# A change to a kernel

A Trainium2 kernel in raw Bass. Each change is traced through the code before it is run; then its result is given, and at the end why.

## The inputs

From the reference program:

~~~python
kernel_name = 'mk_xattn_ffn_d1_seqx_r4_8b2873'
~~~

The reference program's inputs, by name, type and shape:

~~~text
x: float32 [32, 128, 256]
ctx_768: float32 [32, 128, 192]
L0_xattn_Wq: float32 [256, 256]
L0_xattn_bq: float32 [256]
L0_xattn_Wk: float32 [192, 256]
L0_xattn_bk: float32 [256]
L0_xattn_Wv: float32 [192, 256]
L0_xattn_bv: float32 [256]
L0_xattn_Wo: float32 [256, 256]
L0_xattn_bo: float32 [256]
L0_ffn_clip_x: float32 [1]
L0_ffn_clip_down: float32 [1]
L0_ffn_w_gate: float32 [704, 256]
L0_ffn_w_up: float32 [704, 256]
L0_ffn_w_down: float32 [256, 704]
~~~

## The kernel

This version passes the check below. Parts that the changes do not touch are left out, as marked.

~~~python
import math
from contextlib import ExitStack
import concourse.bass as bass
from concourse import mybir
F32 = mybir.dt.float32
BF16 = mybir.dt.bfloat16
I16 = mybir.dt.int16
ALU = mybir.AluOpType
ACT = mybir.ActivationFunctionType
AX = mybir.AxisListType
P = 128
B, S, C = 32, 128, 256
# ... lines 13 to 16 left out
M6 = 6
LASTM = I - 5 * P
KC = C // P
# ... lines 20 to 25 left out
G = 4
GT = G * P
NG = B // G
LATE = B - 1
BEGIN, END = -6, B - 1
class Ix:
    def __init__(self, c, i=None, n=B):
# ... lines 33 to 42 left out
    def count(self, per=1, more=1):
# ... lines 44 to 55 left out
def wait(eng, sem, value):
    if not isinstance(value, int) or value > 0:
        eng.wait_ge(sem, value)
# ... lines 59 to 61 left out
def xattn_ffn(nc, x, ctxT, Wq, Wk, Wv, Wo, vectors, w_gate, w_up, w_down, consts, out):
    with ExitStack() as stack:
        def sb(name, shape, dt=F32):
            return stack.enter_context(nc.sbuf_tensor(name, shape, dt))
# ... lines 66 to 69 left out
        X = sb("X", [P, B, C])
        consts_sb = sb("consts_sb", [P, P + 4])
        ident = consts_sb[:, 0:P]
        headmask = consts_sb[:, P:P + 4]
        evenodd = sb("evenodd", [P, 2])
        own_rows = sb("own_rows", [P, 2])
        spare_row = sb("spare_row", [P, KC, 2])
        ident_bf = sb("ident_bf", [P, P], BF16)
        ones = sb("ones", [P, P])
        vectors_sb = sb("vectors_sb", [P, 2 + KC + C])
# ... lines 80 to 82 left out
        clip_exp = sb("clip_exp", [P, 2])
        sigq = sb("sigq", [P, 2])
        minus_half = sb("minus_half", [P, 1])
        Z = sb("Z", [P, B, C])
        ZMAX = sb("ZMAX", [P, B])
        down_diag = sb("down_diag", [P, KC, P])
        wdmax = sb("wdmax", [P, KC, 3])
        wgT = sb("wgT", [P, KC, M6 * P], BF16)
        wuT = sb("wuT", [P, KC, M6 * P], BF16)
        wdT = sb("wdT", [P, M6, C], BF16)
        wd5 = sb("wd5", [P, 2, C], BF16)
        wscale = sb("wscale", [P, 3, M6])
        winv = sb("winv", [P, 3, M6])
        small = sb("small", [P, 16])
        round_sb = sb("round_sb", [P, 2])
        eps_sb = sb("eps_sb", [P, 1])
# ... lines 99 to 117 stand in the diff
            "dve_hq dve_y dve_xr dve_xqT dve_res xqT_in "
            "pool_clip act_exp act_neg act_km act_xt act_v act_q act_misc act_w16 act_wT act_xr act_silu act_silu5 "
            "act_up act_h1 act_xqT "
            "pool_init pool_less1 pool_less2 pool_eps1 pool_rs1 pool_ka xh_done pool_bo pool_attn pool_eps2 pool_rs2 z_done "
            "pool_h pool_y pool_xc "
            "pe_small pe_wT pe_xqT pe_gate pe_up pe_shared pe_y").split()}
        with ExitStack() as phase_a:
            def sba(name, shape, dt=F32):
                return phase_a.enter_context(nc.sbuf_tensor(name, shape, dt))
            ctx = [sba(f"ctx{k}", [P, 2, S]) for k in range(2)]
            wq = sba("wq", [P, KC, C])
            wk = sba("wk", [P, 2, C])
            wv = sba("wv", [P, 2, C])
            wo = sba("wo", [P, KC, C])
            stats1 = sba("stats1", [P, 6])
            stats2 = sba("stats2", [P, 6])
# ... lines 134 to 155 left out
            wg_f = sba("wg_f", [P, M6, C])
            wu_f = sba("wu_f", [P, M6, C])
            wg_i = sba("wg_i", [P, M6, C], I16)
            wu_i = sba("wu_i", [P, M6, C], I16)
            wg_q = sba("wg_q", [P, M6, C], BF16)
            wu_q = sba("wu_q", [P, M6, C], BF16)
        Hb = sb("Hb", [P, NG, 5, GT])
        Hb5 = sb("Hb5", [P, NG // 2, GT])
        with ExitStack() as phase_b:
            def sbb(name, shape, dt=F32):
                return phase_b.enter_context(nc.sbuf_tensor(name, shape, dt))
            wd_f = sbb("wd_f", [P, KC, M6 * P])
            wd_i = sbb("wd_i", [P, KC, M6 * P], I16)
            wd_q = sbb("wd_q", [P, KC, M6 * P], BF16)
            xs16 = [sbb(f"xs16{k}", [P, G, C], I16) for k in range(2)]
            xs = [sbb(f"xs{k}", [P, KC, G, P], BF16) for k in range(2)]
            xqT = [sbb(f"xqT{k}", [P, KC, GT], BF16) for k in range(4)]
            upc = [sbb(f"upc{k}", [P, GT]) for k in range(3)]
        h16 = [sb(f"h16{k}", [P, 5, GT], I16) for k in range(2)]
        h165 = sb("h165", [P, GT], I16)
        hq = [sb(f"hq{k}", [P, 5, GT], BF16) for k in range(2)]
        hq5 = [sb(f"hq5{k}", [P, GT], BF16) for k in range(2)]
        y = [[sb(f"y{k}{h}", [P, 2, C]) for h in range(2)] for k in range(2)]
        TENANTS = {
            "A": [("T0", 0, "act_neg", 4, 1), ("PV", -1, "dve_o", 1, 1)],
            "B": [("T1", 0, "act_neg", 4, 2), ("K", 2, "act_km", 2, 2)],
# ... lines 182 to 184 left out
        BANK_M, BANK_XT, BANK_WO, BANK_SPARE = [ps_s[:, k, :] for k in range(4)]
# ... lines 186 to 194 left out
        def down_load(eng):
            wd = w_down.rearrange("(k p) i -> p k i", p=P)
            eng.dma_start(wd_f[:, :, 0:I], wd).then_inc(s["wd_in"], 16)
            eng.dma_start(wd_f[:, :, I:I + LASTM], wd[:, :, 5 * P:I]).then_inc(s["wd_in"], 16)
        WEIGHT_CHUNKS = [[(kind, m) for m in ms] for kind in range(3) for ms in ((0, 1, 2, 3), (4, 5))]
        def turned(n):
            bank, emptied, count = ((BANK_XT, "dve_max", B), (BANK_SPARE, "dve_max", B),
                                    (BANK_C[:, :], "dve_neg", 2), (BANK_D[:, :], "dve_neg", 2),
                                    (BANK_M, "dve_o", B - 1), (BANK_SPARE, "act_wT", 2))[n]
            return bank.bitcast(BF16), emptied, count
# ... lines 205 to 213 left out
        STRIPS = [bank[:, :] for bank in ps_g]
# ... lines 215 to 217 left out
        def up_read(i):
            g, m = divmod(i, 5)
            if m in GP[g % 2]:
                return "act_up", gp_count(g) + GP[g % 2].index(m) + 1
            return "dve_h", 5 * g - gp_count(g) + OWN[g % 2].index(m) + 1
        def multiplied(g, m):
            if m in GP[g % 2]:
                return "pool_h", gp_count(g) + GP[g % 2].index(m) + 1
            return "dve_h", 5 * g - gp_count(g) + OWN[g % 2].index(m) + 1
        def one(ap):
            return ap.rearrange("p (o t) -> p o t", o=1)
        def hidden(g, m):
            return Hb[:, g, m, :] if m < 5 else Hb5[:, g // 2, :]
        def group(ap, g):
            return ap[:, G * g:G * (g + 1), :]
# ... lines 233 to 239 left out
        def _(eng):
            def load_x(b):
                wait(eng, s[f"x{b.par}_in"], (b - 2).pair_count(16, 16))
                eng.dma_start(b.of(X), b.rows(x).rearrange("o t c -> t o c")).then_inc(s[f"x{b.par}_in"], 16)
            def load_wo():
                rows = Wo.rearrange("(c k v e d) n -> c e v d k n", c=2, k=2, v=2, e=2)
                for c in range(2):
                    for e in range(2):
                        for v in range(2):
                            at = 64 * c + 32 * e + 16 * v
                            eng.dma_start(wo[at:at + 16, :, :], rows[c, e, v]).then_inc(s["wo_in"], 16)
            def load_ctx(b):
                wait(eng, s["pe_v"], (b - 2).count())
                src = b.rows(ctxT)
                eng.dma_start(ctx[b.par][:, 0:1, :], src[:, 0:P, :].rearrange("o c t -> c o t")) \
                   .then_inc(s[f"ctx{b.par}_in"], 16)
                eng.dma_start(ctx[b.par][0:CK2, 1:2, :], src[:, P:CK, :].rearrange("o c t -> c o t")) \
                   .then_inc(s[f"ctx{b.par}_in"], 16)
            def step(b):
# ... lines 259 to 264 left out
                if b.i is None and b.c == 0:
                    gate_or_up_load(eng, w_up, wu_f, "wu_in")
# ... lines 267 to 276 left out
            gate_or_up_load(eng, w_gate, wg_f, "wg_in")
            load_x(Ix(5))
            batch_steps(step)
            for g in range(1, NG):
                eng.wait_ge(s["pool_xc"], g)
                if g > 1:
                    eng.wait_ge(s["xqT_in"], 16 * (g - 1))
                if g >= 4:
                    eng.wait_ge(s["pe_up"], 5 * (g - 3))
                    eng.wait_ge(s["pe_shared"], (g - 4) // 2 + 1)
                eng.dma_start_transpose(xqT[g % 4][:, :, :].rearrange("p k (t r) -> p (k t) r", r=P),
                                        xs[g % 2][:, :, :, :].rearrange("p k t r -> p (k t r)")) \
                   .then_inc(s["xqT_in"], 16)
            for g in range(NG):
                for half in range(2):
                    if (g, half) == (NG - 1, 1):
                        break
                    added = "dve_res" if half or g == NG - 1 else "pool_y"
# ... lines 295 to 306 stand in the diff
                for _ in range(times):
                    eng.matmul(bank[:, :], stationary, moving, start=True, stop=True)
            eng.wait_ge(s["pool_init"], 2)
            keep_busy(BANK_A, ones[:, :], vaug[0][:, :, :].rearrange("p h d -> p (h d)"), 2)
            keep_busy(BANK_A[:, 0:P], ones[:, :], ones[:, :], 1)
            eng.wait_ge(s["consts_in"], 16)
            eng.wait_ge(s["dve_init"], 2)
            def tenant(b, name, bank):
                chain = TENANTS[bank]
                at, step = [t[0] for t in chain].index(name), b
                while True:
                    at -= 1
                    if at < 0:
                        at, step = len(chain) - 1, step - 1
                        if step.i is None and step.c < BEGIN:
# ... lines 322 to 327 left out
            def project_keys(b):
# ... lines 329 to 331 left out
                tenant(b, "K", "B")
                if n.i is None and n.c == 0:
                    eng.wait_ge(s["wk_in"], 32)
# ... lines 335 to 341 left out
            def project_queries(b):
# ... lines 343 to 346 left out
                if n.i is None and n.c == 0:
                    eng.wait_ge(s["wq_in"], 16)
# ... lines 349 to 354 left out
            def project_values(b):
# ... lines 356 to 359 left out
                if n.i is None and n.c == 0:
                    eng.wait_ge(s["wv_in"], 32)
# ... lines 362 to 364 left out
            def turn_rows(b, bank=BANK_XT):
# ... lines 366 to 369 left out
                for c in range(KC):
                    mm = eng.transpose(bank[:, c * P:(c + 1) * P], xh[n.par][:, c * P:(c + 1) * P], ident[:, :])
                mm.then_inc(s["pe_xt"], 1)
            def project_out(m, bank=BANK_WO):
                if not m.there():
                    return
                if m.i is None and m.c == 0:
                    eng.wait_ge(s["wo_in"], 128)
                wait(eng, s["dve_at"], m.count())
                for k in range(KC):
                    mm = eng.matmul(bank[:, 0:C], attnT[:, k, :], wo[:, k, :],
                                    start=(k == 0), stop=(k == KC - 1))
                mm.then_inc(s["pe_wo"], 1)
            def scores(b):
# ... lines 384 to 392 left out
                for c in range(KC):
                    for w in range(4):
                        rows = slice(32 * w, 32 * w + 32)
                        mm = eng.matmul(ps_s[:, w, 2 * c * P:2 * (c + 1) * P], qT[b.par][rows, c, :],
# ... lines 397 to 407 left out
            def shifted_scores(b):
# ... lines 409 to 414 left out
                for w, bank in enumerate("ABCD"):
                    tenant(b, f"T{w}", bank)
                for c in range(KC):
                    for e in range(2):
                        for w, bank in enumerate(STRIPS):
                            rows, j = slice(32 * w, 32 * w + 32), 2 * c + e
                            mm = eng.matmul(bank[:, j * P:(j + 1) * P], ka[b.par][rows, c, e, :], qa[rows, c, e, :],
# ... lines 422 to 432 left out
            def weigh_tiles(m, tiles, bank):
                strips = bank.rearrange("p (k n v t) -> p k v n t", k=2, n=4, v=2)
# ... lines 435 to 440 left out
            def turn_weights(n):
                kind = WEIGHT_CHUNKS[n][0][0]
                eng.wait_ge(s["dve_wq"], kind + 1)
                bank, emptied, count = turned(n)
                eng.wait_ge(s[emptied], count)
                for at, (kind, m) in enumerate(WEIGHT_CHUNKS[n]):
                    for k in range(KC):
                        src = wd_q[:, k, m * P:(m + 1) * P] if kind == 2 \
                            else (wg_q, wu_q)[kind][:, m, k * P:(k + 1) * P]
                        mm = eng.transpose(bank[:, (at * KC + k) * P:(at * KC + k + 1) * P], src, ident_bf[:, :])
                mm.then_inc(s["pe_wT"], 1)
            def spread_down_scale():
                eng.wait_ge(s["dve_wscale"], 4)
                for k in range(KC):
                    mm = eng.matmul(ps_t[1][:, k * P:(k + 1) * P], ones[:, :], down_diag[:, k, :],
# ... lines 456 to 505 left out
            batch_steps(step)
            last_batches()
            def keep_busy_between(bank, w, times):
                keep_busy(bank, w[:, 1, 0:P], w[:, 0:2, 0:C], times)
            keep_busy_between(BANK_A, wg_q, 8)
            eng.wait_ge(s["act_wT"], 5)
            spread_max(eng, 1)
            keep_busy_between(BANK_A, wg_q, 6)
            def turn_x(tiles):
                bank = (ps_o if tiles[0] == 0 else BANK_C[:, :]).bitcast(BF16)
                eng.wait_ge(s["dve_xc"], 1 + tiles[0] // 2)
                for k in range(KC):
                    for t in tiles:
                        mm = eng.transpose(bank[:, k * GT + t * P:k * GT + (t + 1) * P],
                                           xs[0][:, k, t, :], ident_bf[:, :])
                mm.then_inc(s["pe_xqT"], 1)
# ... lines 522 to 534 stand in the diff
                mm.then_inc(s["pe_up"], 1)
            def shared_gate_up(g):
                wait(eng, s["act_silu5"], g // 2)
                wait(eng, s["dve_hs"], g // 2)
                cols = slice(5 * P, I)
                for even_gate in (True, False):
                    for k in range(KC):
                        for half in range(2):
                            rows = slice(LASTM * half, LASTM * half + LASTM)
                            gates = (half == 0) == even_gate
                            mm = eng.matmul(ps_t[0 if gates else 1][rows, :], (wgT if gates else wuT)[:, k, cols],
                                            xqT[(g - 1 + half) % 4][:, k, :], start=(k == 0), stop=(k == KC - 1))
                mm.then_inc(s["pe_shared"], 1)
            turn_x((0, 1))
            turn_x((2, 3))
            eng.wait_ge(s["act_wT"], 6)
            for g in range(NG):
                if g == 0:
                    eng.wait_ge(s["act_xqT"], 1)
                    eng.wait_ge(s["dve_xqT"], 1)
                else:
                    eng.wait_ge(s["xqT_in"], 16 * g)
                for m in range(5):
                    gate_up(g, m)
                    if m == 0 and g % 2:
                        shared_gate_up(g)
            eng.wait_ge(s["act_silu5"], NG // 2)
            keep_busy_between(BANK_C, wgT, 10)
            eng.wait_ge(s["dve_hs"], NG // 2)
            spread_down_scale()
            keep_busy_between(BANK_C, wgT, 5)
            spread_max(eng, 2)
            keep_busy_between(BANK_C, wgT, 6)
            eng.wait_ge(s["act_misc"], 2)
# ... lines 569 to 575 stand in the diff
                        to = bank[:, t * C:(t + 1) * C]
                        if (g, half, t) == (NG - 1, 1, 1):
                            eng.wait_ge(s["dve_y"], 2 * NG - 3)
                            to = ps_gate[0][:, 0:C]
                        for m in range(5):
                            eng.matmul(to, hq[g % 2][:, m, tok], wdT[:, m, :], start=(m == 0), stop=False)
                        mm = eng.matmul(to, hq5[g // 2 % 2][:, tok], wd5[:, g % 2, :], start=False, stop=True)
                        if t == 1 or (g, half) == (NG - 1, 1):
                            mm.then_inc(s["pe_y"], 1)
        @block.scalar
        def _(eng):
            for dst, src, landed in ((consts_sb[:, :], consts, "consts_in"),
                                     (wk[:, 0, :], Wk[0:P, :], "wk_in"),
                                     (wk[0:CK2 + 1, 1, :], Wk[P:CK + 1, :], "wk_in"),
                                     (wq[:, :, :], Wq.rearrange("(k p) n -> p k n", p=P), "wq_in"),
                                     (vectors_sb[:, :], vectors, "vectors_in")):
                eng.dma_start(dst, src).then_inc(s[landed], 16)
            eng.wait_ge(s["pool_init"], 3)
            eng.activation(small[:, 9:10], eps_sb[:, :], ACT.Exp)
            eng.dma_start(wv[:, 0, :], Wv[0:P, :]).then_inc(s["wv_in"], 16)
            eng.dma_start(wv[0:CK2 + 1, 1, :], Wv[P:CK + 1, :]).then_inc(s["wv_in"], 16)
            def negative(b, w):
                if b.there():
                    wait(eng, s["pe_st"], b.count())
                    wait(eng, s["pe_pv"], (b - 2).count())
                    eng.activation(pT[b.par][:, w, :], STRIPS[w], ACT.Relu, scale=-1.0).then_inc(s["act_neg"], 1)
            def exps(b, half):
                if b.there():
                    tiles = pT[b.par][:, 2 * half:2 * half + 2, :]
                    wait(eng, s["act_neg"], b.count(4, 2 * half + 2))
                    eng.activation(tiles, tiles, ACT.Exp, scale=-1.0).then_inc(s["act_exp"], 1)
            def halves(bank):
                return bank[:, 0:C].rearrange("p (k t) -> p k t", k=KC)
            def queries(n):
                wait(eng, s["pe_q"], n.count())
                if n.i is None and n.c == 0:
                    eng.wait_ge(s["vectors_in"], 16)
# ... lines 613 to 617 left out
            def values(b):
# ... lines 619 to 622 left out
                eng.copy(vaug[b.par][:, :, 0:D], BANK_D[:, 0:C].rearrange("p (h d) -> p h d", h=H)) \
                   .then_inc(s["act_v"], 1)
            def keys(n):
# ... lines 626 to 629 left out
                for e in range(2):
                    eng.activation(km[n.par][:, :, e, :], halves(BANK_B), ACT.Copy, scale=evenodd[:, e:e + 1]) \
                       .then_inc(s["act_km"], 1)
            def rows(n, bank=BANK_XT):
                wait(eng, s["pe_xt"], n.count())
                wait(eng, s["pe_q"], (n - 1).count())
                eng.copy(xhT[:, :, :], halves(bank)).then_inc(s["act_xt"], 1)
# ... lines 637 to 654 left out
            def scale_weights(kind, at):
                eng.wait_ge(s["dve_wscale"], kind + 1)
                src, dst = ((wg_f, wg_i), (wu_f, wu_i), (wd_f, wd_i))[kind]
                if kind == 2:
                    act = eng.activation(dst[:, at // 3, :], src[:, at // 3, :], ACT.Copy,
                                         scale=winv[:, kind, at // 3:at // 3 + 1])
                else:
                    for m in range(at, at + 3):
                        act = eng.activation(dst[:, m, :], src[:, m, :], ACT.Copy, scale=winv[:, kind, m:m + 1])
                if at == 3:
                    act.then_inc(s["act_w16"], 1)
            def copy_weights(n):
# ... lines 667 to 669 left out
                src = turned(n)[0][:, 0:chunks * C]
                if kind == 2:
                    dst, src = wdT[:, m:m + chunks, :], src.rearrange("p (m c) -> p m c", m=chunks)
                    eng.copy(dst, src).then_inc(s["act_wT"], 1)
                else:
                    dst = (wgT, wuT)[kind][:, :, m * P:(m + chunks) * P]
                    eng.copy(dst.rearrange("p k (m i) -> p k m i", m=chunks),
                             src.rearrange("p (m k i) -> p k m i", m=chunks, k=KC)).then_inc(s["act_wT"], 1)
            def steps(b):
                step(b)
                if b.i is None and b.c == 2:
                    eng.activation(clip_exp[:, :], clip_sb[:, :], ACT.Exp, scale=-1.0).then_inc(s["act_misc"], 1)
            def last_batches():
# ... lines 683 to 691 left out
                eng.activation(small[:, 8:9], round_sb[:, 0:1], ACT.Silu)
# ... lines 693 to 696 left out
                eng.copy(wd5[0:LASTM, 0, :], wdT[0:LASTM, 5, :])
                eng.copy(wd5[LASTM:, 1, :], wdT[LASTM:, 5, :]).then_inc(s["act_misc"], 1)
            batch_steps(steps)
            last_batches()
            def round_x(g):
                if g == 0:
                    eng.activation(xs16[0][:, 0:2, :], Z[:, 0:2, :], ACT.Copy, scale=small[:, 3:4]) \
                       .then_inc(s["act_xr"], 1)
                    eng.wait_ge(s["pe_xqT"], 1)
                    eng.copy(xqT[0][:, :, 0:2 * P], ps_o.bitcast(BF16).rearrange("p (k t) -> p k t", k=KC)[:, :, 0:2 * P]) \
                       .then_inc(s["act_xqT"], 1)
                elif g < NG:
                    if g == 2:
                        eng.wait_ge(s["dve_xc"], 2)
                    wait(eng, s["pool_xc"], g - 2)
                    eng.activation(xs16[g % 2][:, :, :], group(Z, g), ACT.Copy, scale=small[:, 3:4]) \
                       .then_inc(s["act_xr"], 1)
            def silu(g, m):
                i = 5 * g + m
                eng.wait_ge(s["pe_gate"], 5 * g + m + 1)
                eng.activation(hidden(g, m), ps_gate[i % 2][:, :], ACT.Silu, scale=gate_scale[:, m:m + 1]) \
                   .then_inc(s["act_silu"], 1)
                if m in GP[g % 2]:
                    nth = gp_count(g) + GP[g % 2].index(m)
# ... lines 721 to 727 stand in the diff
            eng.wait_ge(s["dve_scales"], 2)
            for g in range(NG):
                silu(g, 0)
                if g % 2:
                    round_x(g + 2)
                    eng.wait_ge(s["pe_shared"], g // 2 + 1)
                    eng.activation(hidden(g, 5), ps_t[0][:, :], ACT.Silu, scale=gate_scale[:, 5:6]) \
                       .then_inc(s["act_silu5"], 1)
                silu(g, 1)
                if g % 2 == 0:
                    round_x(g + 2)
                silu(g, 2)
                silu(g, 3)
                silu(g, 4)
# ... lines 742 to 757 stand in the diff
            fills = [(ones[:, :], 1.0), (vaug[0][:, :, :], 1.0), (eps_sb[:, :], EPS), (minus_half[:, :], -0.5),
                     (vaug[1][:, :, :], 1.0), (round_sb[:, 0:1], ROUND), (round_sb[:, 1:2], 0.0), (HMAX[:, :, :], 0.0), (wd5[:, :, :], 0.0),
                     (shifts[:, :], 0.0)]
            for dst, value in fills:
                eng.memset(dst, value).then_inc(s["pool_init"], 1)
            eng.wait_ge(s["pool_init"], NINIT)
            def spare_keys(n):
                wait(eng, s["act_km"], n.count(2, 2))
                wait(eng, s["pe_st"], (n - 2).count())
                row = spare_row[:, :, :].rearrange("p c (e o) -> p c e o", o=1).broadcast_to([P, KC, 2, S])
                eng.tensor_tensor(ka[n.par][:, :, :, :], km[n.par][:, :, :, :], row, ALU.add).then_inc(s["pool_ka"], 1)
            def clip(b):
                if b.there():
                    tiles = pT[b.par][:, 0:2, :]
                    wait(eng, s["act_exp"], b.count(2, 1))
                    eng.tensor_scalar(tiles, tiles, 2.0, FLOOR, ALU.min, ALU.max).then_inc(s["pool_clip"], 1)
            def step(b):
                n, m = b + 3, b - 4
                if b.c < B:
                    clip(b - 1)
                own_n = n.there() and (n.i is not None or n.c > 0)
                own_m = m.there() and (m.i is not None or m.c < B - 2)
                if n.there():
                    wait(eng, s["dve_mv1"], n.count())
                    eng.tensor_tensor(vareps1[:, :], mv1[n.par][:, 1:2], eps_sb[:, :], ALU.add) \
# ... lines 783 to 787 left out
                if m.there():
                    wait(eng, s["dve_mv2"], m.count())
                    eng.tensor_tensor(vareps2[:, :], mv2[m.par][:, 1:2], eps_sb[:, :], ALU.add) \
# ... lines 791 to 796 left out
                if divided.there() and (b.i is not None or b.c < B + 1):
                    wait(eng, s["dve_rc"], divided.count())
                    wait(eng, s["dve_at"], (divided - 1).count())
                    inv = rc[:, :].rearrange("p (h o) -> p h o", o=1).broadcast_to([P, H, D])
                    eng.tensor_tensor(attn[:, :, :], o32[:, :, 0:D], inv, ALU.mult).then_inc(s["pool_attn"], 1)
# ... lines 802 to 811 left out
                if own_n:
# ... lines 813 to 815 left out
                    eng.tensor_scalar(xh[n.par][:, :], X[:, n.c, :], less1[:, 0:1], rstd1[:, 0:1],
                                      ALU.add, ALU.mult).then_inc(s["xh_done"], 1)
                if own_m:
                    wait(eng, s["pool_rs2"], m.count())
                    wait(eng, s["pool_less2"], m.count())
                    eng.tensor_scalar(Z[:, m.c, :], X[:, m.c, :], less2[:, 0:1], rstd2[:, 0:1],
                                      ALU.add, ALU.mult).then_inc(s["z_done"], 1)
                if n.there():
                    if n.i is None and n.c == 0:
                        eng.wait_ge(s["vectors_in"], 16)
                        eng.wait_ge(s["xh_done"], 1)
                    eng.tensor_tensor(n.of(X), n.of(X), bo_sb[:, :, :], ALU.add).then_inc(s["pool_bo"], 1)
# ... lines 828 to 832 left out
            for b in range(LATE, B + 2):
                step(Ix(b))
            for m, vareps, rstd in ((B - 2, vareps2, rstd2), (B - 1, vareps1, rstd1)):
                eng.wait_ge(s["dve_mv2"], m + 1)
                eng.tensor_tensor(vareps[:, :], mv2[m % 2][:, 1:2], eps_sb[:, :], ALU.add).then_inc(s["pool_eps2"], 1)
                eng.wait_ge(s["pool_eps2"], m + 1)
                if m == B - 2:
                    eng.wait_ge(s["z_done"], m)
                eng.tensor_tensor(rstd[:, :], vareps[:, :], minus_half[:, :], ALU.pow).then_inc(s["pool_rs2"], 1)
            def clip_x(g):
                if g < NG:
# ... lines 844 to 852 left out
            for g in range(NG):
                if g % 2:
                    clip_x(g + 2)
                for nth, m in enumerate(GP[g % 2], gp_count(g)):
                    eng.wait_ge(s["act_silu"], 5 * g + m + 1)
                    eng.wait_ge(s["act_up"], nth + 1)
                    eng.tensor_tensor(hidden(g, m), hidden(g, m), upc[nth % 3][:, :], ALU.mult).then_inc(s["pool_h"], 1)
                    if m == 1 and g % 2 == 0:
                        clip_x(g + 2)
            for g in range(NG - 1):
                eng.wait_ge(s["dve_y"], 2 * g + 1)
                yb = y[g % 2][0][:, :, :]
                eng.tensor_tensor(yb, yb, X[:, G * g:G * g + 2, :], ALU.add).then_inc(s["pool_y"], 1)
        @block.vector
        def _(eng):
            for k in range(2):
                eng.memset(ctx[k][CK2:CK2 + 1, 1, :], 1.0).then_inc(s["dve_init"], 1)
            def row_max(b):
                if b.there():
                    wait(eng, s["pe_s"], b.count())
                    eng.tensor_reduce(mx[:, :, :], ps_s[:, :, :].rearrange("p w (j t) -> p w j t", j=4),
                                      AX.X, ALU.max).then_inc(s["dve_max"], 1)
            def clamp_max(b):
                if b.there():
# ... lines 877 to 880 left out
                    to = shifts[:, 16:].rearrange("p (e w r) -> p w r e", e=2, w=4)[:, :, 0:KC, :]
                    eng.tensor_scalar(to, mx[:, :, :].rearrange("p w (c e) -> p w c e", c=KC), CLAMP, LOW - CLAMP,
                                      ALU.min, ALU.max).then_inc(s["dve_m"], 1)
            def shifted_rows(b):
                if b.there():
# ... lines 886 to 890 left out
                    for e in range(2):
                        shift = BANK_M[:, e * P:(e + 1) * P].rearrange("p (o t) -> p o t", o=1).broadcast_to([P, KC, P])
                        rows = eng.scalar_tensor_tensor(out=qa[:, :, e, :], in0=qT[b.par][:, :, :],
                                                        scalar=own_rows[:, e:e + 1], in1=shift,
                                                        op0=ALU.mult, op1=ALU.add)
# ... lines 896 to 911 left out
            small_step = chained("dve_small")
            def weight_max(kind, m):
                if m == 0:
                    landed, count = (("wg_in", 48), ("wu_in", 48), ("wd_in", 32))[kind]
                    eng.wait_ge(s[landed], count)
                if kind == 2:
                    to, w = wdmax[:, m // 3, m % 3:m % 3 + 1], wd_f[:, m // 3, m % 3 * C:(m % 3 + 1) * C]
                else:
                    to, w = wscale[:, kind, m:m + 1], (wg_f, wu_f)[kind][:, m, :]
                largest_of_rows = eng.tensor_reduce(to, w, AX.X, ALU.max, apply_absolute_value=True)
# ... lines 922 to 926 left out
                rows = KC if kind == 2 else M6
                sc, inv = wscale[:, kind, 0:rows], winv[:, kind, 0:rows]
                if kind == 2:
                    weight_step(eng.tensor_reduce(sc, wdmax[:, :, :], AX.X, ALU.max))
                weight_step(eng.tensor_scalar(sc, sc, 1.0 / QMAX, None, ALU.mult))
                eng.reciprocal(inv, sc).then_inc(s["dve_wscale"], 1)
                if kind == 2:
                    for k in range(KC):
                        diag = eng.tensor_scalar(down_diag[:, k, :], ident[:, :], wscale[:, 2, k:k + 1],
                                                 None, ALU.mult)
                    diag.then_inc(s["dve_wscale"], 1)
            def turn_heads(m, bank=BANK_A[:, :]):
# ... lines 939 to 942 left out
                eng.transpose(o32[:, :, :].rearrange("p h r -> p (h r)"), bank).then_inc(s["dve_o"], 1)
                wait(eng, s["dve_o"], m.count())
                eng.reciprocal(rc[:, :], o32[:, :, D]).then_inc(s["dve_rc"], 1)
# ... lines 946 to 952 left out
            def normalise(to, rows, mv, rstd, finished):
                eng.tensor_scalar(to, rows, mv[:, 0:1], rstd[:, 0:1], ALU.subtract, ALU.mult) \
                   .then_inc(s[finished], 1)
            def step(b):
# ... lines 957 to 962 left out
                if (n - 1).there():
                    eng.bn_aggr(mv1[(n - 1).par][:, :], stats1[:, :]).then_inc(s["dve_mv1"], 1)
                    if n.i is None and n.c == 1:
                        eng.wait_ge(s["consts_in"], 16)
                        eng.tensor_tensor(evenodd[:, :], headmask[:, 0:2], headmask[:, 2:4], ALU.add) \
                           .then_inc(s["dve_init"], 1)
                        for e in range(2):
                            row = 16 * (1 - e)
                            spare = ident[:, :].rearrange("p (w r) -> p r w", w=4)[:, row:row + KC, :]
                            eng.tensor_reduce(spare_row[:, :, e], spare, AX.X, ALU.add).then_inc(s["dve_init"], 1)
                        eng.wait_ge(s["dve_init"], 5)
                        eng.tensor_scalar(own_rows[:, :], evenodd[:, :], D ** 0.5, None, ALU.mult)
                        eng.tensor_scalar(spare_row[:, :, :], spare_row[:, :, :], -1.0, None, ALU.mult) \
                           .then_inc(s["dve_init"], 1)
                        eng.wait_ge(s["pool_rs1"], 1)
                        normalise(xh[0][:, :], X[:, 0, :], mv1[0], rstd1, "xh_done")
# ... lines 979 to 989 left out
                if m.there():
                    wait(eng, s["pe_wo"], m.count())
                    wait(eng, s["pool_bo"], m.count())
                    xb = m.of(X)
                    eng.tensor_tensor(xb, BANK_WO[:, 0:C].rearrange("p (o c) -> p o c", o=1), xb, ALU.add) \
# ... lines 995 to 1000 left out
                if (b - 5).there():
                    wait(eng, s["z_done"], (b - 5).count())
                    eng.tensor_reduce((b - 5).of(ZMAX), (b - 5).of(Z), AX.X, ALU.max,
                                      apply_absolute_value=True).then_inc(s["dve_zmax"], 1)
                if m.there():
                    eng.bn_stats(stats2[:, :].rearrange("p (o c) -> p o c", o=1), m.of(X)).then_inc(s["dve_st2"], 1)
                if n.there():
                    eng.bn_stats(stats1[:, :].rearrange("p (o c) -> p o c", o=1), n.of(X)).then_inc(s["dve_st1"], 1)
            def whole_weights(n):
                eng.wait_ge(s["act_w16"], n + 1)
                src, dst = ((wg_i, wg_q), (wu_i, wu_q), (wd_i, wd_q))[n]
                eng.tensor_copy(dst[:, :, :], src[:, :, :]).then_inc(s["dve_wq"], 1)
            def steps(b):
# ... lines 1014 to 1019 left out
                if b.i is None and b.c == 3:
                    eng.tensor_copy(ident_bf[:, :], ident[:, :]).then_inc(s["dve_init"], 1)
                    eng.wait_ge(s["act_misc"], 1)
                    small_step(eng.tensor_scalar(clip_exp[:, :], clip_exp[:, :], 1.0, None, ALU.add))
                    small_step(eng.reciprocal(sigq[:, :], clip_exp[:, :]))
                    small_step(eng.tensor_scalar(sigq[:, :], sigq[:, :], 1.0 / QMAX, None, ALU.mult))
            def residual(m, bank):
                wait(eng, s["pe_wo"], m.count())
                wait(eng, s["pool_bo"], m.count())
                xb = m.of(X)
                eng.tensor_tensor(xb, bank[:, 0:C].rearrange("p (o c) -> p o c", o=1), xb, ALU.add) \
                   .then_inc(s["dve_x1"], 1)
            def statistics(m):
                eng.wait_ge(s["dve_x1"], m.count())
                eng.wait_ge(s["dve_mv2"], (m - 1).count())
                eng.bn_stats(stats2[:, :].rearrange("p (o c) -> p o c", o=1), m.of(X)).then_inc(s["dve_st2"], 1)
            def moments(m):
                eng.wait_ge(s["dve_st2"], m.count())
                eng.wait_ge(s["z_done"], min(m.c - 1, B - 2))
                eng.wait_ge(s["pool_eps2"], m.c - 1)
                eng.bn_aggr(mv2[m.par][:, :], stats2[:, :]).then_inc(s["dve_mv2"], 1)
            def largest_z(m, n=1):
                eng.tensor_reduce(ZMAX[:, m.c:m.c + n], Z[:, m.c:m.c + n, :], AX.X, ALU.max,
                                  apply_absolute_value=True).then_inc(s["dve_zmax"], 1)
            def last_batches():
# ... lines 1045 to 1064 left out
                for half in range(2):
                    heads, cols = slice(8 * half, 8 * half + 8), slice(C * half, C * half + C)
                    k = slice(half, half + 1)
# ... lines 1068 to 1071 left out
                    eng.reciprocal(late_rc[:, heads], late_o[:, heads, D]).then_inc(s["dve_rc"], 1)
                    eng.wait_ge(s["dve_rc"], b.count(1, 1 + half))
                    inv = late_rc[:, heads].rearrange("p (h o) -> p h o", o=1).broadcast_to([P, 8, D])
                    eng.tensor_tensor(late_attn[:, heads, :], late_o[:, heads, 0:D], inv, ALU.mult) \
# ... lines 1076 to 1090 left out
                for m, rstd in ((b - 1, rstd2), (b, rstd1)):
                    eng.wait_ge(s["pool_rs2"], m.count())
                    normalise(Z[:, m.c, :], X[:, m.c, :], mv2[m.par], rstd, "z_done")
                eng.wait_ge(s["z_done"], B)
# ... lines 1095 to 1097 left out
            eng.wait_ge(s["dve_zmax"], B - 3)
            small_step(eng.tensor_reduce(small[:, 0:1], ZMAX[:, :], AX.X, ALU.max))
            eng.tensor_scalar(spread_diag[:, :], ident[:, :], small[:, 0:1], None, ALU.mult).then_inc(s["dve_part"], 1)
            eng.wait_ge(s["pe_small"], 1)
            small_step(eng.tensor_reduce(small[:, 1:2], ps_o[:, 256:256 + P], AX.X, ALU.max))
            small_step(eng.tensor_scalar(small[:, 2:3], small[:, 1:2], sigq[:, 0:1], None, ALU.mult))
            eng.reciprocal(small[:, 3:4], small[:, 2:3]).then_inc(s["dve_scales"], 1)
            def clip_first_x():
                eng.wait_ge(s["dve_scales"], 1)
                eng.tensor_scalar(xs16[0][:, 2:4, :], Z[:, 2:4, :], small[:, 3:4], None, ALU.mult) \
                   .then_inc(s["dve_xr"], 1)
                for half in range(2):
                    bs = slice(2 * half, 2 * half + 2)
# ... lines 1111 to 1117 left out
                eng.tensor_copy(xqT[0][:, :, 2 * P:], turned_x[:, :, 2 * P:]).then_inc(s["dve_xqT"], 1)
            def largest(g, m, n=1):
                if g < 0:
                    return
                if m < 5:
                    for chunk in range(m, m + n):
                        done, count = multiplied(g, chunk)
                        eng.wait_ge(s[done], count)
                    to = HMAX[:, m:m + n, g]
                else:
                    eng.wait_ge(s["dve_hs"], g // 2 + 1)
                    to = HMAX[:, 5, g:g + 1]
                eng.tensor_reduce(to, Hb[:, g, m:m + n, :] if n > 1 else hidden(g, m), AX.X, ALU.max,
                                  apply_absolute_value=True) \
                   .then_inc(s["dve_hmax"], 1)
            def product(g, m):
# ... lines 1134 to 1150 stand in the diff
                shared_product(g)
                product(g, 2)
                largest(g, 0, 3)
                if g % 2:
                    largest(g, 5)
                product(g, 4)
            g = NG - 1
            product(g, 0)
            largest(g - 1, 3, 2)
            shared_product(g)
            product(g, 2)
            product(g, 4)
            largest(g, 0, 3)
# ... lines 1164 to 1178 stand in the diff
                eng.tensor_scalar(hq[g % 2][:, :, tok], h16[g % 2][:, :, tok], QMAX, -QMAX - 1, ALU.min, ALU.max) \
# ... lines 1180 to 1225 stand in the diff
                eng.tensor_tensor(yb, yb, X[:, B - 2 + t, :], ALU.add).then_inc(s["dve_res"], 1)
def kernel(x, ctx_768, L0_xattn_Wq, L0_xattn_bq, L0_xattn_Wk, L0_xattn_bk, L0_xattn_Wv, L0_xattn_bv,
           L0_xattn_Wo, L0_xattn_bo, L0_ffn_clip_x, L0_ffn_clip_down, L0_ffn_w_gate, L0_ffn_w_up,
           L0_ffn_w_down):
    import numpy as np
    import concourse.bacc as bacc
    from concourse.bass_utils import run_bass_kernel_spmd
    consts = np.zeros((P, P + 4), np.float32)
    consts[:, :P] = np.eye(P)
    for p in range(P):
        consts[p, P + p // D % 4] = D ** -0.5
    def padded(*rows):
        stacked = np.concatenate(rows)
        return np.concatenate([stacked, np.zeros((2 * P - len(stacked), C), stacked.dtype)])
    arrays = {
        "x": np.asarray(x),
# ... lines 1242 to 1246 left out
        "vectors": np.concatenate([
            np.broadcast_to(np.concatenate([np.asarray(L0_ffn_clip_x), np.asarray(L0_ffn_clip_down)]), (P, 2)),
            np.asarray(L0_xattn_bq).reshape(KC, P).T,
            np.broadcast_to(np.asarray(L0_xattn_bo), (P, C))], 1),
# ... lines 1251 to 1257 left out
    aps.append(nc.dram_tensor("out", (B, S, C), F32, kind="ExternalOutput").ap())
# ... lines 1259 to 1261 left out
~~~

## The check

Each version is built for the chip and then run in the instruction-level simulator with its race detector on. The run must end, and the outputs must be finite and agree with the reference within bounds. A version can fail by a data race, a semaphore race, a deadlock, NaN or inf, wrong values, a read of memory that it has not written, or a refusal by the build. The simulator fills memory that was never written with NaN and refuses most reads of bytes that still belong to an earlier tile. The race detector takes semaphore waits and drains, with what follows from them, as order. Queue order serves between TensorE's matmuls and transposes, except in the row-tile case below; on another engine it does not order a compute instruction's write after an earlier compute instruction's read, whatever the distance. It also counts as data races, when nothing orders them, two engines on one PSUM bank and 32-partition quadrant, reads included; two matmuls from different row tiles of one tiling mode into one bank and quadrant; and two Pool instructions in which different Q7 cores both read or both write the same 16 partitions, the cores being counted from each operand's start partition. A wait on an engine's compute instruction covers its earlier compute instructions. Most reads of SBUF or PSUM bytes last written under another tensor's name are refused, padding included.

## Change 1, to the kernel above

~~~diff
--- before.py
+++ after.py
@@ -99,19 +99,17 @@
         wdrow = sb("wdrow", [P, C])
         gate_scale = sb("gate_scale", [P, M6])
         up_scale = sb("up_scale", [P, M6])
-        hs = sb("hs", [P, M6])
         HMAX = sb("HMAX", [P, M6, NG])
-        HMAXS = sb("HMAXS", [P, M6, NG])
         spread_diag = sb("spread_diag", [P, P])
         ps_s = pb("ps_s", [P, 4, 512])
         ps_g = [pb(f"ps_g{k}", [P, 512]) for k in range(4)]
         BANK_A, BANK_B, BANK_C, BANK_D = ps_g
         ps_o = ps_s[:, 0, :]
-        ps_up = (ps_s[:, 1, :], ps_s[:, 2, :], ps_s[:, 3, :])
+        ps_up = (ps_s[:, 1, :], ps_s[:, 2, :], ps_s[:, 3, :], ps_s[:, 0, :])
         ps_gate = (BANK_A, BANK_B)
         ps_t = (BANK_C, BANK_D)
         s = {n: sem(n) for n in (
-            "consts_in vectors_in wk_in wq_in wv_in wo_in ctx0_in ctx1_in x0_in x1_in wg_in wu_in wd_in out0_done out1_done "
+            "consts_in vectors_in wk_in wq_in wv_in wo_in ctx0_in ctx1_in x0_in x1_in wg_in wu_in wd_in out00_done out01_done out10_done out11_done "
             "pe_s pe_m pe_st pe_pv pe_k pe_xt pe_v pe_q pe_wo "
             "dve_init dve_max dve_m dve_qa dve_clip dve_o dve_rc dve_at dve_divided dve_x1 dve_st1 dve_st2 dve_mv1 dve_mv2 "
             "dve_zmax dve_small dve_w dve_neg dve_wmax dve_wscale dve_wq dve_part dve_scales dve_xc dve_h dve_hs dve_hmax dve_h16 "
@@ -295,12 +293,13 @@
                     eng.wait_ge(s[added], NG if g == NG - 1 else g + 1)
                     at = G * g + 2 * half
                     eng.dma_start(out[at:at + 2].rearrange("o t c -> t o c"),
-                                  y[g % 2][half][:, :, :]).then_inc(s[f"out{g % 2}_done"], 16)
+                                  y[g % 2][half][:, :, :]).then_inc(s[f"out{g % 2}{half}_done"], 16)
             for t in range(2):
                 eng.wait_ge(s["dve_res"], NG + 1 + t)
-                eng.dma_start(out[B - 2 + t], y[(NG - 1) % 2][1][:, t, :]).then_inc(s[f"out{(NG - 1) % 2}_done"], 16)
+                eng.dma_start(out[B - 2 + t], y[(NG - 1) % 2][1][:, t, :]).then_inc(s["out11_done"], 16)
             for par in range(2):
-                eng.wait_ge(s[f"out{par}_done"], 32 * (NG // 2) + 16 * par)
+                eng.wait_ge(s[f"out{par}0_done"], 16 * (NG // 2))
+                eng.wait_ge(s[f"out{par}1_done"], 16 * (NG // 2 + par))
         @block.tensor
         def _(eng):
             def keep_busy(bank, stationary, moving, times):
@@ -522,13 +521,13 @@
             def gate_up(g, m):
                 i = 5 * g + m
                 cols = slice(m * P, m * P + P)
-                gate, up = ps_gate[i % 2][:, :], ps_up[i % 3]
+                gate, up = ps_gate[i % 2][:, :], ps_up[i % 4]
                 wait(eng, s["act_silu"], i - 1)
                 for k in range(KC):
                     mm = eng.matmul(gate, wgT[:, k, cols], xqT[g % 4][:, k, :], start=(k == 0), stop=(k == KC - 1))
                 mm.then_inc(s["pe_gate"], 1)
-                if i >= 3:
-                    read, count = up_read(i - 3)
+                if i >= 4:
+                    read, count = up_read(i - 4)
                     eng.wait_ge(s[read], count)
                 for k in range(KC):
                     mm = eng.matmul(up, wuT[:, k, cols], xqT[g % 4][:, k, :], start=(k == 0), stop=(k == KC - 1))
@@ -569,7 +568,10 @@
             for g in range(NG):
                 for half in range(2):
                     eng.wait_ge(s["dve_hq"], half + 1 if g == 0 else g + 2)
-                    wait(eng, s["dve_y"], 2 * (g - 2) + half + 1)
+                    if half:
+                        wait(eng, s["dve_res"], g - 1)
+                    else:
+                        wait(eng, s["dve_y"], 2 * (g - 2) + 1)
                     bank = ps_up[1 + half] if g % 2 else ps_gate[half]
                     for t in range(2):
                         tok = slice((2 * half + t) * P, (2 * half + t + 1) * P)
@@ -721,7 +723,8 @@
                     k = nth % 3
                     eng.wait_ge(s["pe_up"], 5 * g + m + 1)
                     wait(eng, s["pool_h"], nth - 2)
-                    eng.copy(upc[k][:, :], ps_up[i % 3]).then_inc(s["act_up"], 1)
+                    eng.activation(upc[k][:, :], ps_up[i % 4], ACT.Copy, scale=up_scale[:, m:m + 1]) \
+                       .then_inc(s["act_up"], 1)
             eng.wait_ge(s["dve_scales"], 1)
             round_x(0)
             round_x(1)
@@ -742,16 +745,15 @@
             eng.wait_ge(s["dve_scales"], 3)
             for half in range(2):
                 tok = slice(half * GT // 2, (half + 1) * GT // 2)
-                for m in range(3):
-                    act = eng.activation(h16[0][:, m, tok], Hb[:, 0, m, tok], ACT.Copy, scale=hs[:, m:m + 1])
-                act.then_inc(s["act_h1"], 1)
+                eng.activation(h16[0][:, 0:3, tok], Hb[:, 0, 0:3, tok], ACT.Copy, scale=small[:, 5:6]) \
+                   .then_inc(s["act_h1"], 1)
             for g in range(1, NG):
                 wait(eng, s["dve_hq"], g if g > 1 else 0)
-                for m in range(3 if g == 1 else 5):
-                    act = eng.activation(h16[g % 2][:, m, :], Hb[:, g, m, :], ACT.Copy, scale=hs[:, m:m + 1])
+                own = slice(0, 4 if g == 1 else 5)
+                act = eng.activation(h16[g % 2][:, own, :], Hb[:, g, own, :], ACT.Copy, scale=small[:, 5:6])
                 if g % 2 == 0:
                     eng.wait_ge(s["dve_hq"], g + 1)
-                    act = eng.activation(h165[:, :], hidden(g, 5), ACT.Copy, scale=hs[:, 5:6])
+                    act = eng.activation(h165[:, :], hidden(g, 5), ACT.Copy, scale=small[:, 5:6])
                 act.then_inc(s["act_h1"], 1)
         @block.gpsimd
         def _(eng):
@@ -1134,17 +1136,19 @@
                 i = 5 * g + m
                 eng.wait_ge(s["act_silu"], i + 1)
                 eng.wait_ge(s["pe_up"], 5 * g + m + 1)
-                eng.tensor_tensor(hidden(g, m), ps_up[i % 3], hidden(g, m), ALU.mult).then_inc(s["dve_h"], 1)
+                eng.scalar_tensor_tensor(hidden(g, m), ps_up[i % 4], up_scale[:, m:m + 1], hidden(g, m),
+                                         ALU.mult, ALU.mult).then_inc(s["dve_h"], 1)
             def shared_product(g):
                 if g % 2:
                     eng.wait_ge(s["act_silu5"], g // 2 + 1)
                     eng.wait_ge(s["pe_shared"], g // 2 + 1)
-                    eng.tensor_tensor(hidden(g, 5), ps_t[1][:, :], hidden(g, 5), ALU.mult).then_inc(s["dve_hs"], 1)
+                    eng.scalar_tensor_tensor(hidden(g, 5), ps_t[1][:, :], up_scale[:, 5:6], hidden(g, 5),
+                                             ALU.mult, ALU.mult).then_inc(s["dve_hs"], 1)
             clip_first_x()
             copy_xT()
+            small_step(eng.tensor_scalar(up_scale[:, :], wscale[:, 1, :], small[:, 2:3], None, ALU.mult))
             eng.tensor_scalar(gate_scale[:, :], wscale[:, 0, :], small[:, 2:3], None, ALU.mult) \
                .then_inc(s["dve_scales"], 1)
-            small_step(eng.tensor_scalar(up_scale[:, :], wscale[:, 1, :], small[:, 2:3], None, ALU.mult))
             for g in range(NG - 1):
                 product(g, 0)
                 largest(g - 1, 3, 2)
@@ -1164,15 +1168,12 @@
             largest(g, 5)
             largest(g, 3, 2)
             eng.wait_ge(s["dve_hmax"], 2 * NG + NG // 2)
-            wide = up_scale[:, :].rearrange("p (m o) -> p m o", o=1).broadcast_to([P, M6, NG])
-            small_step(eng.tensor_tensor(HMAXS[:, :, :], HMAX[:, :, :], wide, ALU.mult))
-            small_step(eng.tensor_reduce(small[:, 0:1], HMAXS[:, :, :].rearrange("p m g -> p (m g)"), AX.X, ALU.max))
+            small_step(eng.tensor_reduce(small[:, 0:1], HMAX[:, :, :].rearrange("p m g -> p (m g)"), AX.X, ALU.max))
             eng.tensor_scalar(spread_diag[:, :], ident[:, :], small[:, 0:1], None, ALU.mult).then_inc(s["dve_part"], 1)
             eng.wait_ge(s["pe_small"], 3)
             small_step(eng.tensor_reduce(small[:, 1:2], ps_o[:, 256:256 + P], AX.X, ALU.max))
             small_step(eng.tensor_scalar(small[:, 4:5], small[:, 1:2], sigq[:, 1:2], None, ALU.mult))
-            small_step(eng.reciprocal(small[:, 5:6], small[:, 4:5]))
-            eng.tensor_scalar(hs[:, :], up_scale[:, :], small[:, 5:6], None, ALU.mult).then_inc(s["dve_scales"], 1)
+            eng.reciprocal(small[:, 5:6], small[:, 4:5]).then_inc(s["dve_scales"], 1)
             def clip_h(g, tok):
                 if g % 2 == 0:
                     eng.tensor_scalar(hq5[g // 2 % 2][:, tok], h165[:, tok], QMAX, -QMAX - 1, ALU.min, ALU.max)
@@ -1180,46 +1181,47 @@
                    .then_inc(s["dve_hq"], 1)
             def first_group(half):
                 tok = slice(half * GT // 2, (half + 1) * GT // 2)
-                for m in (3, 4, 5):
-                    to = h16[0][:, m, tok] if m < 5 else h165[:, tok]
-                    eng.tensor_scalar(to, hidden(0, m)[:, tok], hs[:, m:m + 1], None, ALU.mult) \
-                       .then_inc(s["dve_h16"], 1)
+                for to, src in ((h16[0][:, 3:5, tok], Hb[:, 0, 3:5, tok]), (h165[:, tok], hidden(0, 5)[:, tok])):
+                    eng.tensor_scalar(to, src, small[:, 5:6], None, ALU.mult).then_inc(s["dve_h16"], 1)
                 eng.wait_ge(s["act_h1"], half + 1)
-                eng.wait_ge(s["dve_h16"], 3 * half + 3)
+                eng.wait_ge(s["dve_h16"], 2 * half + 2)
                 clip_h(0, tok)
             def scale_y(g, half):
                 row = one(wdrow[:, :]).broadcast_to([P, 2, C])
                 bank = ps_up[1 + half] if g % 2 else ps_gate[half][:, :]
                 eng.wait_ge(s["pe_y"], 2 * g + half + 1)
-                wait(eng, s[f"out{g % 2}_done"], 32 * (g // 2))
-                eng.tensor_tensor(y[g % 2][half][:, :, :], bank.rearrange("p (b c) -> p b c", b=2), row, ALU.mult) \
-                   .then_inc(s["dve_y"], 1)
+                if half == 0:
+                    wait(eng, s[f"out{g % 2}0_done"], 16 * (g // 2))
+                raw = bank.rearrange("p (b c) -> p b c", b=2)
+                scaled = raw if half else y[g % 2][0][:, :, :]
+                eng.tensor_tensor(scaled, raw, row, ALU.mult).then_inc(s["dve_y"], 1)
             eng.wait_ge(s["dve_scales"], 3)
             for half in range(2):
                 first_group(half)
-            for m in (3, 4):
-                eng.tensor_scalar(h16[1][:, m, :], hidden(1, m), hs[:, m:m + 1], None, ALU.mult).then_inc(s["dve_h16"], 1)
+            eng.tensor_scalar(h16[1][:, 4, :], hidden(1, 4), small[:, 5:6], None, ALU.mult).then_inc(s["dve_h16"], 1)
+            small_step(eng.tensor_scalar(wdrow[:, :], ps_t[1][:, 0:C], small[:, 4:5], None, ALU.mult))
             for g in range(NG):
                 if g + 1 < NG:
                     eng.wait_ge(s["act_h1"], g + 3)
                     wait(eng, s["pe_y"], 2 * g)
                     if g == 0:
-                        eng.wait_ge(s["dve_h16"], 8)
+                        eng.wait_ge(s["dve_h16"], 5)
                     clip_h(g + 1, slice(0, GT))
-                if g == 0:
-                    small_step(eng.tensor_scalar(wdrow[:, :], ps_t[1][:, 0:C], small[:, 4:5], None, ALU.mult))
                 scale_y(g, 0)
                 if g < NG - 1:
                     scale_y(g, 1)
                     eng.wait_ge(s["dve_y"], 2 * g + 2)
-                    yb = y[g % 2][1][:, :, :]
-                    eng.tensor_tensor(yb, yb, X[:, G * g + 2:G * g + 4, :], ALU.add).then_inc(s["dve_res"], 1)
+                    wait(eng, s[f"out{g % 2}1_done"], 16 * (g // 2))
+                    scaled = (ps_up[2] if g % 2 else ps_gate[1][:, :]).rearrange("p (b c) -> p b c", b=2)
+                    eng.tensor_tensor(y[g % 2][1][:, :, :], scaled, X[:, G * g + 2:G * g + 4, :], ALU.add) \
+                       .then_inc(s["dve_res"], 1)
             eng.wait_ge(s["dve_y"], 2 * NG - 1)
             yb = y[(NG - 1) % 2][0][:, :, :]
             eng.tensor_tensor(yb, yb, X[:, B - 4:B - 2, :], ALU.add).then_inc(s["dve_res"], 1)
             for t in range(2):
                 g = NG - 1
                 eng.wait_ge(s["pe_y"], 2 * NG + t)
+                wait(eng, s["out11_done"], 16 * (NG // 2 - 1))
                 yb = y[g % 2][1][:, t, :]
                 eng.tensor_tensor(yb, (ps_up[2], ps_gate[0])[t][:, 0:C], wdrow[:, :], ALU.mult).then_inc(s["dve_y"], 1)
                 eng.wait_ge(s["dve_y"], 2 * NG + t)
~~~

### Trace

1. Hunks in order.
 - `hs` and `HMAXS` go. `ps_up` gains `ps_s[:, 0, :]`, which is also `ps_o` and `BANK_M`. Two out semaphores become four.
 - SP: output DMAs increment `out{g%2}{half}_done`; the final waits are per half.
 - PE `gate_up`: up bank is `i % 4`, guard is `up_read(i - 4)`.
 - PE down product: half 1 waits on `dve_res`, half 0 on `dve_y`.
 - ACT: `upc` copy is scaled by `up_scale`; quantising merges chunks with `small[:, 5:6]`; for g = 1 it takes chunks 0..3.
 - DVE: products fold in `up_scale`; `up_scale` is computed before `gate_scale`.
 - DVE: the maximum is taken over `HMAX`; the reciprocal raises `dve_scales`; `dve_h16` counts shrink.
 - DVE: `scale_y` half 1 scales in place in PSUM, then adds X into `y`; `wdrow` moves earlier; the out waits move.

2. Fourth up bank, first trips. i = 0,1,2,3 use ps_s banks 1,2,3,0; i = 4 returns to bank 1. Is bank 0 still in use at i = 3? `turn_x((0, 1))` writes `ps_o`, and ACT copies it out with `act_xqT`. PE at g = 0 runs `eng.wait_ge(s["act_xqT"], 1)` before any `gate_up`. DVE's earlier read of `ps_o[:, 256:256 + P]` for `small[:, 1:2]` precedes `dve_scales` 1, which precedes the rounding that `turn_x` waits for. Bank 0 is free.

3. Reuse. i = 4 waits `up_read(0)`, i = 20 waits `up_read(16)`, i = 39 waits `up_read(35)`. Each is the previous tenant of bank i % 4, read by ACT (`act_up`) or DVE (`dve_h`), and the function returns the matching counter. Gate banks keep period 2 with `act_silu` i-1, the count that includes product i-2. Simultaneous readers of two different i near each other sit in different banks.

4. Last trip: i = 39 lands in bank 0, and `spread_max(eng, 2)` uses `ps_o` next. Its body is omitted, but the value it spreads, `spread_diag`, is signalled by `dve_part` only after `product(7, 4)` and after every `largest` has waited for its product. The diagonal cannot be read sensibly earlier; nothing changed in that wait. DVE then waits `pe_small` 3 before reading.

5. `up_scale` availability. `small_step(eng.tensor_scalar(up_scale...` now comes before `gate_scale`, whose increment makes `dve_scales` 2. ACT waits for 2 before `silu`, and a wait on a DVE instruction covers its earlier ones. For DVE itself, is the write finished before `product(0, 0)`? The instruction is built before `small_step` receives it, so the increment and wait follow it; the helper's body is omitted, yet existing uses (`clip_exp`, then reciprocal) rely on that form. Inputs `wscale[:, 1, :]` and `small[:, 2:3]` are finished then.

6. Legality of `scalar_tensor_tensor(hidden, ps_up, up_scale, hidden, mult, mult)`. The positional order matches the keyword order in `shifted_rows`. There is one PSUM tensor input, which the Trainium skill's PSUM page allows per VectorE instruction, and output is fp32 SBUF. ACT.Copy with a [P,1] scale is already used with `winv`.

7. Values. Formerly maximum = max(|h|·up_scale); now hidden already contains up_scale, through DVE own chunks, ACT `upc` for Pool chunks, and `shared_product` for chunk 5. Is any chunk scaled zero or two times? GP and OWN split the five, each path multiplies once, and `hs` (the other multiplication) is gone everywhere. Chunk 5 uses column 5 on all 128 rows, as `hs[:, 5:6]` did. Unused HMAX entries are filled with 0.0. Only rounding order differs.

8. `small[:, 5:6]`: reciprocal raises `dve_scales` to 3 and both ACT and DVE wait for 3 before quantising. `small[:, 4:5]` comes through `small_step`.

9. Chunk split and counts. Group 0: ACT 0..2, DVE 3..4 and `h165`. `dve_h16` is 2 then 4, matching `2 * half + 2`. Group 1: ACT `slice(0, 4)`, DVE chunk 4, giving 5, matching the wait of 5. `act_h1` is 2 after group 0 and 3 after group 1, matching `g + 3` at g = 0. For g = 2 ACT waits `dve_hq` 2 (group 0 clipped) before h16[0], then 3 before `h165`. These hold.

10. `wdrow` earlier: it reads `ps_t[1]`, written by `spread_down_scale`, before the third `pe_small`; DVE has waited for 3. PE's filler afterwards uses BANK_C, another bank. `small_step` completes it before `scale_y`.

11. In-place scaling, g = 0, half 1: DVE waits `pe_y` 2, reads and writes ps_gate[1], fp32, `dve_y` = 2; then waits `dve_y` 2, reads the bank and adds X into y[0][1], `dve_res` = 1. A 4-byte VectorE write to PSUM is allowed. Does PE overwrite too soon? At g = 2 half 1, PE waits `dve_res` 1, exactly group 0's add. At g = 3 it waits 2 (group 1). At g = 7 it waits 6, group 5, for ps_up[2]. Half 0 waits `dve_y` 1 at g = 2, 11 at g = 7. The last t = 1 product waits `dve_y` 13, which is group 6 half 0 on BANK_A. PE's `start=True` clears bits, so the DVE-written data does not leak in.

12. Out semaphores. Totals: out00 4×16 = 64, out10 64, out01 64, out11 3×16 + 2×16 = 80. The final waits are 64 and 16·(4+par) = 64, 80. At g = 2, y[0][0] is written after out00 ≥ 16 and y[0][1] after out01 ≥ 16. At g = 7, y[1][0] needs 48. The last pieces wait out11 ≥ 48, groups 1, 3, 5. Can two DMAs in flight meet a partial wait? Each slot is rewritten only after its own DMA lands, so only the last two overlap. At t = 1 the repeated wait for 48 may coincide with t = 0's increments, but 48 was already reached in DVE's own past at t = 0. The closing wait is for the full 80.

13. Cycles. DVE at g waits for DMA g-2, which needs `pool_y` g-1 and `dve_res` g-1, both earlier. PE at g half 1 needs `dve_res` g-1 from DVE iteration g-2; DVE iteration g-1 needs `pe_y` 2(g-1), from PE group g-2. All dependencies point backward. `dve_res` totals 7+1+2 = 10, matching SP's NG and NG+1+t.

14. Weighing. The riskiest new access is DVE's second use of the PSUM bank after in-place scaling, closed by `eng.wait_ge(s["dve_y"], 2 * g + 2)` on DVE and `wait(eng, s["dve_res"], g - 1)` on PE. Next is bank 0 at i = 3, closed by `act_xqT`. SBUF shrinks and only two semaphores are added. No fault was found; the forecast is a pass, with residual risk in the omitted helpers.

Verdict before the run: it passes the check (chance of passing: 90 in 100).

### Result

The version passed the check.

## Why change 1 passed

A near version read memory that it had not written, or went out of bounds:

~~~text
RuntimeError: Attempt to read data for sbuf tensor up_scale (id: 32) accessed memory that's uninitialized
~~~

From that version to this one:

~~~diff
--- before.py
+++ after.py
@@ -1147,4 +1147,5 @@
             clip_first_x()
             copy_xT()
+            small_step(eng.tensor_scalar(up_scale[:, :], wscale[:, 1, :], small[:, 2:3], None, ALU.mult))
             eng.tensor_scalar(gate_scale[:, :], wscale[:, 0, :], small[:, 2:3], None, ALU.mult) \
                .then_inc(s["dve_scales"], 1)
~~~

The easiest break is the new early use of `up_scale`. It is now read as the scalar of each DVE product and as the `scale=up_scale[:, m:m + 1]` of the ACT copy into `upc`. Its one writer is `small_step(eng.tensor_scalar(up_scale[:, :], wscale[:, 1, :], small[:, 2:3], None, ALU.mult))`, which now stands before the `gate_scale` write.

`gate_scale` raises `dve_scales` to 2, and ACT waits for 2 before its group loop. By the check's rule a wait on an engine's compute instruction covers its earlier compute instructions, so ACT sees `up_scale` written. DVE's own products follow `act_silu`, which follows the same wait.

The near version differs by that one line and stopped with "sbuf tensor up_scale (id: 32) accessed memory that's uninitialized". The message names the tensor, not the reader; it was likely the first up copy on ACT or the first product on DVE.

The other risk is half 1 of the output, scaled in place in PSUM. DVE waits `dve_y` at `2 * g + 2` before the add, and PE waits `wait(eng, s["dve_res"], g - 1)` before refilling the bank: 1 at g = 2, 6 at g = 7. Per the PSUM skill page, VectorE may write PSUM with 4-byte dtypes, and this data is fp32.

On a chip. No chip run of this version is shown, and a pass in the simulator leaves that open.

The trace in hindsight. Step 5 decided it: it found the writer of `up_scale` and tied it to `dve_scales` 2. Step 11 closed the in-place PSUM use.

One false step. Step 3: "the count that includes product i-2". The guard is `wait(eng, s["act_silu"], i - 1)`, which counts silu 0 to i-2; silu is the reader of the gate bank, so the step's conclusion stands.

The recounts agree: `dve_h16` 2, 4, 5; `act_h1` 3 at g = 0; 64 and 80 on the out semaphores; `dve_res` 10.

Steps 5, 8 and 10 rest on the left-out body of `small_step`, step 4 on that of `spread_max`, step 7 on the lists GP and OWN. The pass settles these doubts for the simulator only.

To carry over. When a scale factor is moved from a late step into an earlier product, find its only writer and check that it stands before the increment every new reader waits for, on each engine that now reads it.
